# A change to a kernel

A Trainium2 kernel in Tile for eight cores. Each change is traced through the code before it is run; then its result is given, and at the end why.

## The inputs

From the reference program:

~~~python
kernel_name = 'mk_macaron_d2_jaxref_r8_e49966'
~~~

The reference program's inputs, by name, type and shape, before any split over the cores:

~~~text
L0_attn_x: bfloat16 [8, 512, 128]
L0_attn_w_qkv: bfloat16 [128, 384]
L0_attn_w_out: bfloat16 [128, 128]
L0_attn_b_out: bfloat16 [128]
L0_ffn_router_w: bfloat16 [8, 128]
L0_ffn_w_gate: bfloat16 [8, 128, 256]
L0_ffn_w_up: bfloat16 [8, 128, 256]
L0_ffn_w_down: bfloat16 [8, 256, 128]
L1_attn_W: bfloat16 [128, 384]
L1_attn_b: bfloat16 [384]
L1_ffn_U1: bfloat16 [128, 32]
L1_ffn_V1: bfloat16 [32, 512]
L1_ffn_b1: bfloat16 [512]
L1_ffn_U2: bfloat16 [512, 32]
L1_ffn_V2: bfloat16 [32, 128]
L1_ffn_b2: bfloat16 [128]
~~~

## The kernel

This version passes the check below. Parts that the changes do not touch are left out, as marked.

~~~python
import numpy as np
import ml_dtypes
import concourse.tile as tile
from concourse import mybir, bass
BF = mybir.dt.bfloat16
F32 = mybir.dt.float32
ACT = mybir.ActivationFunctionType
ALU = mybir.AluOpType
AX = mybir.AxisListType
PSUM = bass.MemoryType.PSUM
D = 128
NE = 8
H2 = 256
EPS = 1e-5
LO, HI = float(np.exp(-60.0)), float(np.exp(60.0))
ALL_OK = 8.0 * 128.0 * 68.0 - 0.5
class _Buf:
    def __init__(self, tag, make):
        self.tag, self.make, self.t, self.users = tag, make, None, []
    def __getitem__(self, k):
        return self.t[k]
class _Task:
    __slots__ = ("eng", "dur", "fn", "deps", "uses", "mode", "tab", "pri", "succ", "cp", "start", "end", "idx", "ndep", "rdy", "early", "stage", "cols", "load")
class _Plan:
    LAT = {"PE": 197, "DVE": 160, "ACT": 155, "POOL": 80, "DMA": 0, "NET": 0, "SP": 0}
    SELF = {"PE": 0, "DVE": 127, "ACT": 150, "POOL": 60, "DMA": 0, "NET": 1350, "SP": 0}
    def __init__(self, caps, tab=None):
        self.caps, self.tab, self.tasks, self.stage = caps, tab, [], ""
    def buf(self, tag, make):
        return _Buf(tag, make)
    def add(self, eng, dur, fn, deps=(), uses=(), mode=None, tab=None, pri=0):
        t = _Task()
        t.eng, t.dur, t.fn, t.uses, t.mode, t.tab, t.pri, t.stage, t.rdy = eng, dur, fn, list(uses), mode, tab, pri, self.stage, 0.0
        t.cols, t.load = None, 0
# ... lines 35 to 46 left out
    def lat(self, a, b):
        return self.SELF[a.eng] if a.eng == b.eng else self.LAT[a.eng]
    def run(self):
        ts = self.tasks
# ... lines 51 to 120 left out
    def emit(order):
        for t in order:
            for b in t.uses:
                if b.t is None:
                    b.t = b.make()
            if t.fn is not None:
                t.fn()
def input_shard_spec():
    return {"L0_attn_x": (("core_a", "core_b", "hbm"), None, None)}
def _tok():
    c = np.arange(512)
    return np.where(c < 256, 2 * (c % 128) + c // 128, c)
def kernel(tc, ins, outs):
# ... lines 134 to 139 left out
    ident = np.eye(128, dtype=np.float32).astype(bf)
    pp = np.arange(128)
    kmask = np.zeros((128, 8), np.float32)
    kmask[pp, (pp % 64) // 8] = 1.0
    mb = np.stack([np.where(pp[:, None] <= pp[None, :], 0.0, -1e30), np.where(pp[:, None] < pp[None, :], 0.0, -1e30)], 1)
    mb = mb.astype(bf)
    ind = np.kron(np.eye(4), np.ones((1, 128))).astype(bf)
# ... lines 147 to 150 left out
    d_ind = nc.inline_tensor(ind, "c_ind")
    x_d = ins["L0_attn_x"]
    out_d = outs[0]
    from contextlib import ExitStack
    with ExitStack() as es:
        cst = es.enter_context(tc.tile_pool(name="cst", bufs=1))
        wk = es.enter_context(tc.tile_pool(name="wk", bufs=2))
        pbig = es.enter_context(tc.tile_pool(name="pbig", bufs=2, space=PSUM))
        pgen = es.enter_context(tc.tile_pool(name="pgen", bufs=3, space=PSUM))
        pacc = es.enter_context(tc.tile_pool(name="pacc", bufs=1, space=PSUM))
        pdr = es.enter_context(tc.tile_pool(name="pdr", bufs=1, space=bass.MemoryType.DRAM))
        sy, gp, sc, v, te = nc.sync, nc.gpsimd, nc.scalar, nc.vector, nc.tensor
        O = {'m22': ('act', 'act', 'pool', 'pool'), 'm21': ('pool', 'pool', 'dve', 'pool'), 'ls': '00101100101011', 'ue22': '0110', 'ue10': '10000110', 'm11': ('act', 'dve', 'pool', 'pool'), 'ue20': '00110011', 'r21': True, 'ln': '01000001100011', 'r20': True, 'm20': ('dve', 'dve', 'dve', 'pool'), 'ue21': '1011', 'rs20': '1', 'oua': '000', 'q2': '1111', 'm10': ('dve', 'dve', 'dve', 'dve'), 'ue11': '00101100', 'r11': True, 'pa0': 20000, 'pa1': 20000, 'r10': True, 'nsp0': 1, 'rs10': '1', 'r22': False, 'ao': '110', 'tab0': 'exp', 'rs11': '0', 'pa2': 0, 'nsp2': 0, 'nsp1': 0, 'pad': 16, 'gb0': False, 'gb1': False, 'gb2': False, 'kz1': 'dpdpdddd', 'sp': {'qk0': -1000, 'l10': -2000, 'r11': -8000, 'a22': 2000, 'm22': -2000, 'f22': -8000, 'at1': -1000, 'r22': -1000, 'f11': -8000, 'ao0': 2000, 'qk1': -2000, 'r20': -1000, 'l21': -2000, 'ao2': -1000, 'w': 8000, 'r21': 4000, 'l30': -4000, 'r10': 4000, 'at0': -1000}, 'kz0': 'addadddd', 'pm1': 1000, 'pm0': 0, 'pm2': 0, 'th20': '0000'}
        P = _Plan({"big": 2, "gen": 3, "accL": 1, "accR": 1, "th": 3, "pexp": 8, "sil": 8, "hh": 8, "xg": 8, "tt": 4, "sm": 24, "xn": 4, "xT": 6, "ou": 2,
                   "on": 2, "oT": 2, "gt": 4, "ut": 8, "hg": 4, "p2": 4, "pc": 4}, O.get("tab0", "silu"))
        def ctile(shape, dt, name):
            return cst.tile(shape, dt, name=name)
        def load(eng, shape, dt, src, name):
            t = ctile(shape, dt, name)
            eng.dma_start(out=t[:], in_=src)
            return t
        x_src = [x_d[:, 0:256, :].rearrange("o (p j) d -> p (o j) d", j=2), x_d[:, 256:512, :].rearrange("o (j p) d -> p (o j) d", j=2)]
        xin = [load(sy, [128, 2, 128], BF, x_src[h], "xin%d" % h) for h in range(2)]
        idn = load(sc, [128, 128], BF, d_ident[:, :], "idn")
        rw = load(sc, [8, 128], BF, ins["L0_ffn_router_w"][:, :], "rw")
        sc.preload_act_table(ACT.Silu if O.get("tab0", "silu") == "silu" else ACT.Exp)
        g_src = ins["L0_ffn_w_gate"].rearrange("e d h -> d e h")
        u_src = ins["L0_ffn_w_up"].rearrange("e d h -> d e h")
        d_src = ins["L0_ffn_w_down"].rearrange("e (b p) d -> p e b d", b=2)
        wgs, wus, wds = {}, {}, {}
        for i, (a, b) in enumerate([(0, 2), (2, 4), (4, 8)]):
            tg = load(sy, [128, b - a, H2], BF, g_src[:, a:b], "wg%d" % i)
            tu = load(sy, [128, b - a, H2], BF, u_src[:, a:b], "wu%d" % i)
            td = load(sy, [128, b - a, 2, 128], BF, d_src[:, a:b], "wd%d" % i)
            for e in range(a, b):
                wgs[e], wus[e], wds[e] = tg[:, e - a], tu[:, e - a], td[:, e - a]
        wqkv = load(sy, [128, 384], BF, ins["L0_attn_w_qkv"][:, :], "wqkv")
        trg = load(sy, [128, 2, 512], BF, d_trig[:, :, :], "trg")
        kmk = load(sy, [128, 8], F32, d_kmask[:, :], "kmk")
        wo = ctile([128, 128], BF, "wo")
        wo_src = ins["L0_attn_w_out"].rearrange("(r b x) d -> b r x d", r=4, b=2)
# ... lines 192 to 206 left out
        def dma_at(t_ns, prev=[None]):
            t = P.add("DMA", 0, None, deps=[prev[0]])
            t.dur = 0
            if prev[0] is not None:
                t.dur = max(0, t_ns - prev_t[0])
            else:
                t.dur = t_ns
            prev[0], prev_t[0] = t, max(t_ns, prev_t[0])
            return t
# ... lines 216 to 219 left out
        D_late = dma_at(11500)
        def PE(cols, n, fn, deps, uses=(), mode=None, load=1, **k):
            t = P.add("PE", cols * 0.55 + 4 * n, fn, deps, uses, mode, **k)
            t.cols, t.load = cols, cols * load
            return t
        def DV(cols, fn, deps, uses=(), psum=True, extra=0, dur=None, **k):
            return P.add("DVE", dur if dur is not None else (65 + 1.04 * cols if psum else 65 + 0.52 * cols) + extra, fn, deps, uses, **k)
        def AC(cols, fn, deps, uses=(), tab=None, dur=None, **k):
            return P.add("ACT", dur or 51 + 0.833 * cols, fn, deps, uses, tab=tab, **k)
        def PO(dur, fn, deps, uses=(), **k):
            return P.add("POOL", dur, fn, deps, uses, **k)
        def ps(tag, shape, dt, name):
            pool, t = {"big": (pbig, "big"), "gen": (pgen, "gen")}[tag]
            return P.buf(tag, lambda: pool.tile(shape, dt, tag=t, name=name))
        ACC = pacc.tile([128, 512], F32, tag="acc", name="ACC")
        def half(side, a):
            o = 256 * (side == "R")
            return P.buf("acc" + side, lambda: ACC[:, o:o + 256].rearrange("p (a b) -> p a b", a=a))
        def sb(tag, shape, dt, name):
            def make():
                if tag not in ("sil", "gt", "hh", "ut", "pexp", "xg", "pc"):
                    return wk.tile(shape, dt, tag=name, name=name, bufs=P.caps[tag])
                if len(shape) == 3:
                    a, b = shape[1:]
                    return wk.tile([128, a * b], dt, tag=name, name=name, bufs=P.caps[tag])[:].rearrange("p (a b) -> p a b", a=a)
                a, b, c = shape[1:]
                return wk.tile([128, a * b * c], dt, tag=name, name=name, bufs=P.caps[tag])[:].rearrange("p (a b c) -> p a b c", a=a, b=b)
            return P.buf(tag, make)
        pre = [""]
        def one(shape, dt, name):
            nm = pre[0] + name
            return P.buf(None, lambda: cst.tile(shape, dt, name=nm))
# ... lines 252 to 256 left out
        R = ctile([128, 68], F32, "R")
        onef = ctile([128, 1], F32, "onef")
        PW = (256, 2, 128, 128)
# ... lines 260 to 265 left out
        K_one = PO(135, lambda: gp.memset(ones1[:], 1.0), [], pri=1e4)
        K_ein = PO(41, lambda: gp.memset(einv[:], float(np.exp(np.float64(-1.0)))), [], pri=1e4)
        K_onf = PO(30, lambda: gp.memset(onef[:], 1.0), [], pri=1e4)
        K_v2 = PO(31, lambda: gp.memset(V2a[:, :, 128:129], 1.0), [], pri=1e4)
        warm = ps("gen", [128, 512], F32, "warm")
        wt = None
        for i in range(O.get("nw", 26)):
            wt = PE(256, 0, lambda: te.matmul(warm[:, 0:256], lhsT=wz[:, 0:128], rhs=wz[:, 0:256], start=True, stop=True), [K_wz, wt], [warm],
                       pri=1e6 if i < 8 else -1e6)
        prw = ps("gen", [128, 8], BF, "prw")
        t = PE(8, 1, lambda: te.transpose(prw[:], rw[:], idn[0:8, 0:8]), [D_rw], [prw])
        T_rw = DV(8, lambda: v.tensor_copy(rwT[:], prw[:]), [t], [prw])
        lnc, gec = [0], [0]
        def opt(k, i, d="0"):
            o = O.get(k, "")
            return (o[i] if i < len(o) else d) == "1"
        fb = [None]
        def keep_warm(t, n=1):
            if fb[0] is not None and O.get("fl", 1):
                for _ in range(n * O.get("fl", 1)):
                    PE(256, 0, lambda: te.matmul(fb[0][:, 0], lhsT=wz[:, 0:128], rhs=wz[:, 0:256], start=False, stop=True, skip_group_check=True),
                          [t] + list(xs3[1][1].values()), [fb[0]], pri=-1e6)
        def stage(nm):
            P.stage = nm
            return True
        def layernorm(x, tx, js=(0, 1)):
            xn, xT = sb("xn", [128, 2, 128], BF, "xn"), sb("xT", [128, 256], BF, "xT")
            out = {}
            i = lnc[0]
            lnc[0] += 1
            for js_ in ([(j,) for j in js] if opt("ls", i) else [js]):
                n, j0 = len(js_), js_[0]
                st, mv = sb("sm", [128, 2, 6], F32, "st"), sb("sm", [128, 2, 2], F32, "mv")
                ve, rs = sb("sm", [128, 2], F32, "ve"), sb("sm", [128, 2], F32, "rs")
                pT = ps("gen", [128, 256], BF, "pT")
                def f(js=js_, st=st):
                    for j in js:
                        v.bn_stats(st[:, j, :], x[:, j, :])
                t1 = DV(0, f, [tx[j] for j in js_], [st, x], dur=202 * n)
                def f(js=js_, st=st, mv=mv):
                    for j in js:
                        v.bn_aggr(mv[:, j, :], st[:, j, :])
                t2 = DV(0, f, [t1], [st, mv], dur=75 * n)
                t3 = DV(0, lambda j0=j0, n=n, ve=ve, mv=mv: v.tensor_scalar(ve[:, j0:j0 + n], mv[:, j0:j0 + n, 1], EPS, None, ALU.add), [t2], [mv, ve], dur=70)
                t4 = PO(287 + 188 * n, lambda j0=j0, n=n, ve=ve, rs=rs: gp.tensor_tensor(rs[:, j0:j0 + n], ve[:, j0:j0 + n], nhalf[:, j0:j0 + n], ALU.pow),
                        [t3, K_nh], [ve, rs])
                tT = []
                for j in js_:
                    t5 = DV(0, lambda j=j, mv=mv, rs=rs: v.tensor_scalar(xn[:, j, :], x[:, j, :], mv[:, j, 0:1], rs[:, j:j + 1], ALU.subtract, ALU.mult),
                            [t4], [x, mv, rs, xn], dur=223 if lnc[0] <= 2 else 256)
                    tT.append(PE(128, 1, lambda j=j, pT=pT: te.transpose(pT[:, 128 * j:128 * j + 128], xn[:, j, :], idn[:]), [t5, D_idn], [xn, pT]))
                    keep_warm(tT[-1])
                sl = slice(128 * j0, 128 * j0 + 128 * n)
                if opt("ln", i):
                    t6 = AC(128 * n, lambda sl=sl, pT=pT: sc.copy(xT[:, sl], pT[:, sl]), tT, [pT, xT])
                else:
                    t6 = DV(0, lambda sl=sl, pT=pT: v.tensor_copy(xT[:, sl], pT[:, sl]), tT, [pT, xT], dur=65 + 66 * n)
                t6.early = t4
                for j in js_:
                    out[j] = t6
            return xT, out
        rex = []
        def route(xT, tx, js, on_act, after=None):
            n = len(js)
            lg = ps("gen", [128, n, 8], F32, "lg")
# ... lines 331 to 335 left out
            def f():
                for i, j in enumerate(js):
                    te.matmul(lg[:, i, :], lhsT=xT[:, 128 * j:128 * j + 128], rhs=rwT[:], start=True, stop=True)
# ... lines 339 to 347 left out
            def f():
                for i in range(n):
                    v.max(m8[:, i, :], ls[:, i, :])
# ... lines 351 to 353 left out
            def f():
                for i in range(n):
                    v.scalar_tensor_tensor(ww[:, i, :], ls[:, i, :], m8[:, i, 1:2], sg[:, i, :], ALU.is_ge, ALU.mult,
                                           accum_out=s1[:, i:i + 1])
# ... lines 358 to 360 left out
            def f():
                for i in range(n):
                    v.tensor_scalar(ge[:, i, :], ww[:, i, :], rc[:, i:i + 1], None, ALU.mult)
            t10 = DV(0, f, [t9], [ww, rc, ge], dur=133 * n)
            return ge, t10
        def spread(ge, tg, n, nm):
            W = 128 * n
            pg, gT, gB = ps("gen", [8, W], F32, "pgT"), one([8, W], BF, "gT" + nm), one([128, 8, W], BF, "gB" + nm)
            dr = pdr.tile([8, W], BF, name="dr" + pre[0] + nm)
            def f():
                for k in range(n):
                    te.matmul(pg[:, 128 * k:128 * k + 128], lhsT=ge[:, k, :], rhs=idn[:], start=True, stop=True)
            t = PE(W, n, f, [tg, D_idn], [pg, ge])
            t = DV(W, lambda: v.tensor_copy(gT[:], pg[:]), [t], [pg, gT])
            t = P.add("SP", 2300, lambda: sy.dma_start(out=dr[:], in_=gT[:]), [t], [gT])
            return gB, P.add("SP", 2300 + 6 * W, lambda: sy.dma_start(out=gB[:], in_=dr[:].unsqueeze(0).to_broadcast([128, 8, W])), [t], [gB])
        def wdep(k, e):
            return D_w[k, 0 if e < 2 else 1 if e < 4 else 2]
        def bank_start(deps, uses=()):
            return PE(512, 1, lambda: te.matmul(ACC[:], lhsT=wz[:, 0:128], rhs=wz[:], start=True, stop=False, skip_group_check=True),
                      [K_wz] + deps, uses)
        def half_zero(acc, deps):
            return DV(0, lambda: v.memset(acc[:], 0.0), deps, [acc], dur=290)
        def moe(x, xT, tx, ge, tg, js, nm, side="L", after=None, accdep=(), nsp=0, started=None, gB=None):
            n, j0 = len(js), js[0]
            W = 128 * n
            U = 512 // (2 * W)
            sl = slice(128 * j0, 128 * j0 + W)
            acc = half(side, 2)
            tl = None
            ta, td, tx = started, [], [tx[j] for j in js]
            after = after if isinstance(after, list) else [after]
            for p in range(4 // U):
                E0 = 2 * U * p
                mode = O.get("m" + nm, ("dve",) * 4)[p]
                split = p < nsp
                th = opt("th" + nm, p)
                split = split and not th
                s = sb("sil", [128, 2 * U, 2, W], BF, "sil")
                gt = sb("gt", [128, 2 * U, 2, W], BF, "gt") if split else None
                big = None if split or th else ps("big", [128, 2 * U, 2, W], F32, "gg")
                tgt = []
                for q in range(2):
                    dst = ps("gen", [128, U, 2, W], F32, "g") if split or th else big
                    def f(q=q, dst=dst, o=0 if split or th else U * q, E0=E0):
                        for i in range(U):
                            for b in range(2):
                                te.matmul(dst[:, o + i, b, :], lhsT=wgs[E0 + U * q + i][:, 128 * b:128 * b + 128], rhs=xT[:, sl], start=True, stop=True)
                    t = PE(512, 2 * U, f, tx + [wdep("g", E0 + U * q + U - 1)], [dst, xT])
                    if split:
                        t = DV(512, lambda q=q, dst=dst, gt=gt: v.tensor_copy(gt[:, U * q:U * q + U], dst[:]), [t], [dst, gt])
                    if th:
                        tn = sb("th", [128, U, 2, W], F32, "tn")
                        t = AC(512, lambda tn=tn, dst=dst: sc.activation(tn[:], dst[:], ACT.Tanh, scale=0.5), [t], [dst, tn], tab="exp")
                        t = DV(512, lambda q=q, tn=tn, dst=dst, s=s: v.scalar_tensor_tensor(s[:, U * q:U * q + U], tn[:], 1.0, dst[:], ALU.add, ALU.mult),
                               [t], [dst, tn, s])
                    tgt.append(t)
                if th:
                    ts = tgt
                else:
                    src = gt if split else big
                    ts = tl = AC(1024, lambda s=s, src=src: sc.activation(s[:], src[:], ACT.Silu), tgt + after, [s, src], tab="silu")
                    ts = [ts, ts]
                sca = 0.5 if th else 1.0
                pb, xg = ps("gen", [128, 2 * U, W], F32, "pb"), sb("xg", [128, 2 * U, W], BF, "xg")
                xb = lambda: xT[:, sl].unsqueeze(1).to_broadcast([128, 2 * U, W])
                def f(E0=E0, pb=pb):
                    for i in range(2 * U):
                        for k in range(n):
                            te.matmul(pb[:, i, 128 * k:128 * k + 128], lhsT=ge[:, k, E0 + i:E0 + i + 1].to_broadcast([128, 128]),
                                      rhs=idn[:], start=True, stop=True)
                if gB is None:
                    t1 = PE(512, 4, f, [tg, D_idn], [pb, ge])
                if gB is not None:
                    gs = lambda E0=E0: gB[0][:, E0:E0 + 2 * U, :]
                    if sca != 1.0:
                        tb = DV(512, lambda gs=gs, xg=xg, sca=sca: v.scalar_tensor_tensor(xg[:], gs(), sca, xb(), ALU.mult, ALU.mult), [gB[1]] + tx, [gB[0], xg, xT])
                    elif mode == "pool":
                        tb = PO(1110, lambda gs=gs, xg=xg: gp.tensor_tensor(xg[:], gs(), xb(), ALU.mult), [gB[1]] + tx, [gB[0], xg, xT])
                    else:
                        tb = DV(512, lambda gs=gs, xg=xg: v.tensor_tensor(xg[:], gs(), xb(), ALU.mult), [gB[1]] + tx, [gB[0], xg, xT], psum=False)
                elif mode == "dve":
                    tb = DV(512, lambda pb=pb, xg=xg, sca=sca: v.scalar_tensor_tensor(xg[:], pb[:], sca, xb(), ALU.mult, ALU.mult), [t1] + tx, [pb, xg, xT])
                else:
                    pc = sb("pc", [128, 2 * U, W], BF, "pc")
                    t1 = AC(512, lambda pb=pb, pc=pc, sca=sca: sc.activation(pc[:], pb[:], ACT.Copy, scale=sca), [t1], [pc, pb])
                    if mode == "pool":
                        tb = PO(1110, lambda pc=pc, xg=xg: gp.tensor_tensor(xg[:], pc[:], xb(), ALU.mult), [t1] + tx, [pc, xg, xT])
                    else:
                        tb = DV(512, lambda pc=pc, xg=xg: v.tensor_tensor(xg[:], pc[:], xb(), ALU.mult), [t1] + tx, [pc, xg, xT], psum=False)
                for q in range(2):
                    u, hh = ps("gen", [128, U, 2, W], F32, "u"), sb("hh", [128, U, 2, W], BF, "hh")
                    def f(q=q, u=u, xg=xg, E0=E0):
                        for i in range(U):
                            for b in range(2):
                                te.matmul(u[:, i, b, :], lhsT=wus[E0 + U * q + i][:, 128 * b:128 * b + 128], rhs=xg[:, U * q + i, :], start=True, stop=True)
                    t = PE(512, 2 * U, f, [tb, wdep("u", E0 + U * q + U - 1)], [u, xg])
                    tu, us = t, u
                    if split or opt("ue" + nm, 2 * p + q):
                        us = sb("ut", [128, U, 2, W], BF, "ut")
                        if opt("ue" + nm, 2 * p + q):
                            tu = AC(512, lambda u=u, us=us: sc.copy(us[:], u[:]), [t], [u, us])
                        else:
                            tu = DV(512, lambda u=u, us=us: v.tensor_copy(us[:], u[:]), [t], [u, us])
                    th = DV(512, lambda us=us, hh=hh, s=s, q=q: v.tensor_tensor(hh[:], us[:], s[:, U * q:U * q + U], ALU.mult),
                            [ts[q], tu], [us, hh, s], psum=us is u)
                    if ta is None:
                        ta = half_zero(acc, [t] + list(accdep))
                    def f(q=q, hh=hh, E0=E0):
                        for i in range(U):
                            e = E0 + U * q + i
                            for b in range(2):
                                for k in range(n):
                                    te.matmul(acc[:, k, :], lhsT=hh[:, i, b, 128 * k:128 * k + 128], rhs=wds[e][:, b, :],
                                              start=False, stop=(e == NE - 1 and b == 1), skip_group_check=True)
                    td.append(PE(512, 4, f, [ta, th, wdep("d", E0 + U * q + U - 1)] + td[-1:], [acc, hh]))
            xo = one([128, 2, 128], F32, "xm" + nm)
            res = {}
            for js_ in ([(j,) for j in js] if opt("rs" + nm, 0) else [js]):
                k, m = len(js_), js_[0]
                t = DV(128 * k, lambda k=k, m=m: v.tensor_tensor(xo[:, m:m + k], acc[:, m - j0:m - j0 + k], x[:, m:m + k], ALU.add), td, [acc, x, xo])
                for j in js_:
                    res[j] = t
            return xo, res, tl
        def ffn(x, tx, xT, tT, js, nm, dst=None, after=None):
            xo = one([128, 2, 128], F32, nm) if dst is None else dst
            res = {}
            for j in js:
                hf = ps("big", [128, 4, 128], F32, "hf")
                hg = sb("hg", [128, 4, 128], BF, "hg")
                acc = ps("gen", [128, 128], F32, "facc")
                t = PE(512, 1, lambda hf=hf: te.matmul(hf[:], lhsT=b1[:], rhs=idt[:], start=True, stop=False, skip_group_check=True),
                       [D_late, tT[j].early], [hf], load=0)
                def f(j=j, hf=hf):
                    for q in range(4):
                        te.matmul(hf[:, q, :], lhsT=W1[:, q, :], rhs=xT[:, 128 * j:128 * j + 128], start=False, stop=True, skip_group_check=True)
                t = PE(512, 4, f, [t, tT[j], T_W1], [hf, xT])
                keep_warm(t, 2)
                after = AC(512, lambda hf=hf, hg=hg: sc.activation(hg[:], hf[:], ACT.Gelu_apprx_tanh), [t, after], [hg, hf], tab="gelu")
                t0 = PE(128, 1, lambda acc=acc: te.matmul(acc[:], lhsT=ones1[:], rhs=b22[:], start=True, stop=False, skip_group_check=True),
                        [T_b22, t], [acc], load=0)
                def f(hg=hg, acc=acc):
                    for q in range(4):
                        te.matmul(acc[:], lhsT=hg[:, q, :], rhs=W2[:, q, :], start=False, stop=(q == 3), skip_group_check=True)
                t0 = PE(512, 4, f, [t0, after, T_W2], [acc, hg])
                keep_warm(t0)
                res[j] = DV(128, lambda j=j, acc=acc: v.tensor_tensor(xo[:, j, :], acc[:], x[:, j, :], ALU.add), [t0, tx[j]], [acc, x, xo])
            return xo, res, after
        J2 = (0, 1)
        xi = [P.buf(None, lambda h=h: xin[h]) for h in range(2)]
        n1 = [stage("l1%d" % h) and layernorm(xi[h], {j: D_x0 if h == 0 else D_x1 for j in J2}) for h in range(2)]
        g1 = [stage("r1%d" % h) and route(*n1[h], J2, O.get("r1%d" % h, False)) for h in range(2)]
        K_vz = []
        for i in range(4):
            def f(i=i):
                gp.memset(Vz[:, i], 0.0)
                gp.memset(Vz[:, i, :, 8:16], 1.0)
                gp.memset(Vz[:, i, :, 56:64], 1.0)
            K_vz.append(PO(790, f, [n1[h][1][j].early for h in range(2) for j in J2] + K_vz[-1:]))
        t = bank_start([])
        m1 = [stage("m1%d" % h) and moe(xi[h], *n1[h], *g1[h], J2, "1%d" % h, "LR"[h], after=list(rex), started=t) for h in range(2)]
        xs1 = [m[:2] for m in m1]
        wqr = ctile([128, 2, 16, 2, 4], BF, "wqr")
        wsrc = wqkv[:, 0:256].rearrange("p (t h a b) -> p t h a b", t=2, h=16, a=2)
        def f():
            for t in range(2):
                gp.tensor_scalar(wqr[:, t, :, 0, :], wsrc[:, t, :, 1, :], -1.0, 0.0, ALU.mult, ALU.add)
                gp.tensor_copy(wqr[:, t, :, 1, :], wsrc[:, t, :, 0, :])
        T_wqr = PO(760, f, [D_late])
        bo2, b22 = ctile([1, 2, 128], BF, "bo2"), ctile([1, 128], BF, "b22")
        def f():
            for j in range(2):
                gp.tensor_copy(bo2[:, j, :], bo[:])
        T_bo2 = PO(460, f, [D_late])
        T_b22 = PO(260, lambda: gp.tensor_scalar(b22[:], b2[:], 0.5, 0.0, ALU.mult, ALU.add), [D_late])
        qT = [one([128, 256], BF, "qT%d" % h) for h in range(2)]
        kz = [one([128, 8, 256], BF, "kz%d" % h) for h in range(2)]
        def qkv1(h, xT, tx):
            c0 = 256 * h
            kr = one([128, 256], BF, "kr%d" % h)
            tk, tq = [], None
            for t in (1, 0):
                pq = ps("gen", [128, 2, 256], F32, "pq")
                tt = sb("tt", [128, 2, 256], BF, "tt")
                def f(t=t, pq=pq):
                    te.matmul(pq[:, 0, :], lhsT=wqkv[:, 128 * t:128 * t + 128], rhs=xT[:], start=True, stop=True)
                    te.matmul(pq[:, 1, :], lhsT=wqr[:, t].rearrange("p h a b -> p (h a b)"), rhs=xT[:], start=True, stop=True)
                t1 = PE(512, 2, f, [tx[0], tx[1], T_wqr, D_late], [pq, xT])
                t2 = DV(512, lambda tt=tt, pq=pq: v.tensor_tensor(tt[:], pq[:], trg[:, :, c0:c0 + 256], ALU.mult), [t1, D_late], [tt, pq])
                dst = qT[h] if t == 0 else kr
                t3 = DV(256, lambda tt=tt, dst=dst: v.tensor_tensor(dst[:], tt[:, 0, :], tt[:, 1, :], ALU.add), [t2], [tt, dst], psum=False)
                if t == 1:
                    for m in (0, 4, 1, 5, 2, 6, 3, 7):
# ... lines 554 to 564 left out
            def f():
                for j in range(2):
                    te.matmul(pv[:, j], lhsT=xT[:, 128 * j:128 * j + 128], rhs=wqkv[:, 256:384], start=True, stop=True)
            t1 = PE(256, 2, f, [tx[0], tx[1], D_late], [pv, xT])
            def f():
                for j in range(2):
                    v.tensor_copy(Vz[:, 2 * h + j].rearrange("p g (a x) -> p g a x", a=2)[:, :, :, 0:8], pv[:, j])
# ... lines 572 to 574 left out
        def attn_pair(ch, kh, m, acc, halves, qk, ta, after):
# ... lines 576 to 580 left out
            FILL = O.get("fill%d" % ("%d%d" % (qh, js[0]) != "00"), 2) * (1 if W == 256 else 2)
            for rp in range(2):
                big = ps("big", [128, 2, len(kts), W], F32, "sb")
                p = sb("pexp", [128, 2, len(kts), W], BF, "pexp")
                mk = 4 * rp + m
                def f(mk=mk, big=big):
                    for i, kt in enumerate(kts):
                        for rr in range(2):
                            te.matmul(big[:, rr, i, :], lhsT=kz[kt // 2][64 * rr:64 * rr + 64, mk, 128 * (kt % 2):128 * (kt % 2) + 128],
                                      rhs=qT[qh][64 * rr:64 * rr + 64, q0:q0 + W], start=True, stop=True)
# ... lines 591 to 595 left out
            def f():
                for i, kt in enumerate(kts):
                    for r in range(4):
                        te.matmul(acc[32 * r:32 * r + 32, b, 0:W], lhsT=Vz[:, kt, 2 * r + b, 32 * mp:32 * mp + 32],
                                  rhs=pe[r % 2][:, r // 2, i, :], start=False, stop=True, skip_group_check=True)
            t3 = PE(512, 4, f, ts + [ta] + [qk[k // 2][2] for k in kts], halves + pe, mode="col")
            def f():
                for i in range(FILL):
                    te.matmul(acc[0:32, b, 0:W], lhsT=wz[:, 0:32], rhs=wz[:, 0:W], start=False, stop=True, skip_group_check=True)
            if FILL:
                PE(W * FILL, 0, f, [t1, ta], halves, mode="col", pri=-1e6)
            return after, t3
        rcs = []
        def attn_out(ch, ci, acc, halves, td):
            h, js = ch
            q0 = 128 * js[0]
            ou, on, oT = sb("ou", [128, 2, 256], BF, "ou"), sb("on", [128, 2, 128], BF, "on"), sb("oT", [128, 256], BF, "oT")
            rc = R[:, 32 * h:32 * h + 32].rearrange("p (j g) -> p j g", j=2)
            xo = one([128, 2, 128], F32, "xa%d" % ci)
            x = xs1[h][0]
            res = {}
            for js_ in ([(j,) for j in js] if opt("ao", ci) else [js]):
                n, j0 = len(js_), js_[0]
                sl = slice(128 * j0, 128 * (j0 + n))
                al = slice(128 * j0 - q0, 128 * (j0 + n) - q0)
                jl = slice(j0, j0 + n)
                pn, pT, po = ps("gen", [128, 2, 2, 8, 2, 8], BF, "pn"), ps("gen", [128, 256], BF, "poT"), ps("gen", [128, 2, 128], F32, "po")
                if opt("oua", ci):
                    t1 = AC(256 * n, lambda sl=sl, al=al: sc.copy(ou[:, :, sl], acc[:, :, al]), td, [ou] + halves)
                else:
                    t1 = DV(256 * n, lambda sl=sl, al=al: v.tensor_copy(ou[:, :, sl], acc[:, :, al]), td, [ou] + halves)
                def f(js=js_, pn=pn):
                    for j in js:
                        for b in range(2):
                            te.transpose(pn[:, j, b], ou[:, b, 128 * j:128 * j + 128], idn[:])
                t2 = PE(256 * n, 2 * n, f, [t1], [pn, ou])
                vw = lambda pn=pn: pn[:].rearrange("p j b g s d -> p j (b g) s d")
                t3 = DV(0, lambda jl=jl, vw=vw: v.reciprocal(rc[:, jl], vw()[:, jl, :, 1, 0]), [t2], [pn], dur=65 + 133 * n)
                rcs.append(t3)
                t4 = DV(128 * n, lambda jl=jl, vw=vw, n=n: v.tensor_tensor(on[:, jl].rearrange("p j (g d) -> p j g d", d=8), vw()[:, jl, :, 0, :],
                                                                          rc[:, jl].unsqueeze(3).to_broadcast([128, n, 16, 8]), ALU.mult), [t3], [on, pn])
                def f(js=js_, pT=pT):
                    for j in js:
                        te.transpose(pT[:, 128 * j:128 * j + 128], on[:, j, :], idn[:])
                t5 = PE(128 * n, n, f, [t4], [pT, on])
                t6 = DV(0, lambda sl=sl, pT=pT: v.tensor_copy(oT[:, sl], pT[:, sl]), [t5], [oT, pT], dur=65 + 66 * n)
                t0 = PE(128 * n, 1, lambda po=po, jl=jl, n=n: te.matmul(po[:, jl, :], lhsT=ones1[:], rhs=bo2[:, 0:n, :], start=True, stop=False, skip_group_check=True),
                        [T_bo2, t4], [po], load=0)
                def f(js=js_, po=po):
                    for j in js:
                        te.matmul(po[:, j, :], lhsT=oT[:, 128 * j:128 * j + 128], rhs=wo[:], start=False, stop=True, skip_group_check=True)
                t7 = PE(128 * n, n, f, [t6, t0], [po, oT])
                t = DV(128 * n, lambda po=po, jl=jl: v.tensor_tensor(xo[:, jl], po[:, jl], x[:, jl], ALU.add), [t7] + [xs1[h][1][j] for j in js_], [po, xo, x])
                for j in js_:
                    res[j] = t
            return xo, res
        silu1 = [m1[0][2], m1[1][2]]
        n2 = [stage("l2%d" % h) and layernorm(*xs1[h]) for h in range(2)]
        qk = [stage("qk%d" % h) and qkv1(h, *n2[h]) for h in range(2)]
        CH = [(0, (0, 1)), (1, (0,)), (1, (1,))]
        xs2, n3, ge3 = [], [], []
        prev = silu1
        for ci, ch in enumerate(CH):
            two = len(ch[1]) == 2
            stage("at%d" % ci)
            if two:
                halves = [half("L", 1), half("R", 1)]
                acc = ACC[:].rearrange("p (a b) -> p a b", a=2)
                ta = bank_start(list(xs1[0][1].values()) + list(xs1[1][1].values()), halves)
            else:
                acc = half("L", 2)
# ... lines 667 to 688 left out
        def f():
            te.transpose(pu[:, 0, :], U1[:], idn[:])
            for q in range(4):
                te.transpose(pu[:, 1 + q, :], U2[:, q, :], idn[:])
        t1 = PE(640, 5, f, [D_late], [pu])
        t2 = DV(640, lambda: v.tensor_copy(uT[:], pu[:]), [t1], [pu], psum=False)
        t3 = PE(512, 1, lambda: te.matmul(pw[:], lhsT=uT[:, 0, :], rhs=V1[:], start=True, stop=True), [t2], [pw])
        T_W1 = DV(512, lambda: v.tensor_copy(W1[:], pw[:].rearrange("p (f d) -> p f d", f=4)), [t3], [pw])
        def f():
            for q in range(4):
                te.matmul(pw2[:, q, :], lhsT=uT[:, 1 + q, :], rhs=V2[:], start=True, stop=True)
# ... lines 700 to 702 left out
        for ci, (h, js) in enumerate(CH):
# ... lines 704 to 711 left out
        xs3 = [m[:2] for m in m2]
# ... lines 713 to 715 left out
        def f():
            for t in range(2):
                te.transpose(pw3[:, t, :], W1a[:, 128 * t:128 * t + 128], idn[:])
        t1 = PE(256, 2, f, [D_late], [pw3])
        t2 = DV(0, lambda: v.tensor_copy(wT[:], pw3[:]), [t1], [pw3], dur=198)
        def f():
            te.matmul(pw4[:, 0:128], lhsT=wT[:, 0, :], rhs=wT[:, 1, :], start=True, stop=True)
            te.matmul(pw4[:, 128:129], lhsT=wT[:, 1, :], rhs=bqc[:], start=True, stop=True)
        t3 = PE(140, 2, f, [t2, D_late], [pw4])
# ... lines 725 to 728 left out
        def proj2(h, js, xT5, t5):
            q2 = one([128, 256], BF, "q2_%d%d" % (h, js[0]))
            for j in js:
# ... lines 732 to 736 left out
                if opt("q2", t, "1"):
                    tq2[t] = AC(128, lambda pq=pq, sl=sl: sc.activation(q2[:, sl], pq[:], ACT.Identity, bias=qb[:, 0:1]), [t1, T_qb], [pq, q2])
                else:
                    tq2[t] = DV(128, lambda pq=pq, sl=sl: v.tensor_scalar(q2[:, sl], pq[:], qb[:, 0:1], None, ALU.add), [t1, T_qb], [pq, q2], extra=60)
                keep_warm(t1)
                pv = ps("gen", [128, 128], F32, "pv2")
                def f(pv=pv, sl=sl):
                    te.matmul(pv[:], lhsT=ones1[:], rhs=bv[:], start=True, stop=False)
                    te.matmul(pv[:], lhsT=xT5[:, sl], rhs=W1a[:, 256:384], start=False, stop=True)
                t1 = PE(256, 2, f, [t5[j], D_late], [pv, xT5])
                tv2[t] = DV(128, lambda t=t, pv=pv: v.tensor_copy(V2a[:, t, 0:128], pv[:]), [t1, K_v2], [pv])
        def keys2(t):
            return 2 if t < 2 else t + 1
        def mask2(t, kt):
            return 0 if kt == t or t == 1 else 1 if t == 0 else None
        def attn2(h, js, x4, tx4, ci, after):
            xo = one([128, 2, 128], F32, "xb%d" % ci)
            res = {}
            for j in js:
                t = 2 * h + j
                n = keys2(t)
                sl = slice(128 * j, 128 * j + 128)
                big = ps("big", [128, 4, 128], F32, "s2")
                p2 = sb("p2", [128, 4, 128], BF, "p2")
                def mm(kts, j=j, t=t, sl=sl, big=big):
                    for kt in kts:
                        te.matmul(big[:, kt, :], lhsT=x5[kt][0][:, 128 * (kt % 2):128 * (kt % 2) + 128], rhs=q2s[t][:, sl], start=True, stop=mask2(t, kt) is None)
                        if mask2(t, kt) is not None:
                            te.matmul(big[:, kt, :], lhsT=idn[:], rhs=mkb[:, mask2(t, kt), :], start=False, stop=True)
                ts = [PE(128 * (n + 1), n + 1, lambda mm=mm, n=n: mm(range(n)), [tq2[t], D_late] + [x5[k][1] for k in range(n)],
                         [big, q2s[t]] + [x5[k][0] for k in range(n)])]
                keep_warm(ts[0], 2)
                after = AC(128 * n, lambda p2=p2, big=big, n=n: sc.activation(p2[:, 0:n], big[:, 0:n], ACT.Exp, scale=scd),
                           ts + [after], [p2, big], tab="exp")
                po = ps("gen", [128, 130], F32, "po2")
                def f(n=n, po=po, p2=p2):
                    for kt in range(n):
                        te.matmul(po[:, 0:129], lhsT=p2[:, kt, :], rhs=V2a[:, kt, 0:129], start=(kt == 0), stop=(kt == n - 1))
                t1 = PE(129 * n, n, f, [after] + [tv2[k] for k in range(n)], [po, p2])
                r2 = R[:, 64 + t:65 + t]
                t2 = DV(0, lambda po=po, r2=r2: v.reciprocal(r2, po[:, 128:129]), [t1], [po], dur=75)
                rcs.append(t2)
                res[j] = DV(0, lambda po=po, r2=r2, j=j: v.scalar_tensor_tensor(xo[:, j, :], po[:, 0:128], r2, x4[:, j, :], ALU.mult, ALU.add),
                            [t2, tx4[j]], [po, xo, x4], dur=260)
            return xo, res, after
        def final(ci):
            if ci == 0:
                return P.buf(None, lambda: fin[0][:].rearrange("p (j d) -> p j d", j=2))
            class _One:
                t = fin[ci + 1]
                tag, users = None, []
                def __getitem__(self, k):
                    return fin[ci + 1][:]
            return _One()
        fb[0] = half("L", 1)
        x4s, gel = [], m2[-1][2]
        for ci, (h, js) in enumerate(CH):
            stage("l4%d" % ci)
            l = layernorm(*xs3[ci], js)
            stage("f1%d" % ci)
            a, b, gel = ffn(*xs3[ci], *l, js, "xf%d" % ci, after=gel)
            x4s.append((a, b))
        ex2 = gel
        x6s = []
        for ci, (h, js) in enumerate(CH):
            stage("l5%d" % ci)
            l = layernorm(*x4s[ci], js)
            stage("pj%d" % ci)
            proj2(h, js, *l)
            stage("a2%d" % ci)
            a, b, ex2 = attn2(h, js, *x4s[ci], ci, ex2)
            x6s.append((a, b))
        gel = ex2
        fts = []
        for ci, (h, js) in enumerate(CH):
            stage("l6%d" % ci)
            l = layernorm(*x6s[ci], js)
            stage("f2%d" % ci)
            _, b, gel = ffn(*x6s[ci], *l, js, "", dst=final(ci), after=gel)
            fts.append(list(b.values()))
        ind, junk, cnt = ctile([128, 68], F32, "ind"), ctile([128, 68], F32, "junk"), ctile([128, 1], F32, "cnt")
        t1 = DV(0, lambda: v.tensor_scalar(ind[:], R[:], LO, None, ALU.is_ge), rcs, dur=100)
        t2 = DV(0, lambda: v.scalar_tensor_tensor(junk[:], R[:], HI, ind[:], ALU.is_le, ALU.mult, accum_out=cnt[:]), [t1], dur=150)
        t3 = DV(0, lambda: v.tensor_copy(fin[1][:], cnt[:].to_broadcast([128, 2])), [t2], dur=70)
        nb = None
        for ci in range(3):
            k = len(fts[ci])
            nb = P.add("NET", 730 * k + (400 if ci == 0 else 0), None, fts[ci] + [nb])
            P.add("NET", 1556 if ci == 0 else 780, None, [nb])
        for t in P.tasks:
            t.pri += O.get("sp", {}).get(t.stage, 0)
        for i, d in O.get("pp", {}).items():
            if i < len(P.tasks):
                P.tasks[i].pri += d
        order = P.run()
        E_ = mybir.EngineType
        with tc.manual_schedule(engines={E_.PE, E_.Activation, E_.DVE, E_.Pool}):
            P.emit(order)
        def softmax_rows(S, n, scale, nm):
            mx, nb = sb("sm", [128, 1], F32, "zmx"), sb("sm", [128, 1], F32, "znb")
            p = sb("p2", [128, 4, 128], BF, "zp")
            pT, p2 = ps("gen", [128, 4, 128], BF, "zpT"), sb("p2", [128, 4, 128], BF, "zp2")
            P.add("DVE", 1, lambda: v.reduce_max(mx[:], S, axis=AX.X), (), [mx])
            P.add("DVE", 1, lambda: v.tensor_scalar(nb[:], mx[:], -scale, None, ALU.mult), (), [mx, nb])
            P.add("ACT", 1, lambda: sc.activation(p[:].rearrange("p a b -> p (a b)")[:, 0:128 * n], S, ACT.Exp, bias=nb[:], scale=scale), (), [p, nb])
            def f():
                for kt in range(n):
                    te.transpose(pT[:, kt, :], p[:, kt, :], idn[:])
            P.add("PE", 1, f, (), [pT, p])
            P.add("DVE", 1, lambda: v.tensor_copy(p2[:, 0:n], pT[:, 0:n]), (), [pT, p2])
            return p2
        def attn1_exact(h):
            xo = one([128, 2, 128], F32, "xa%d" % h)
            for j in range(2):
                on = sb("on", [128, 128], BF, "zon")
                for m in range(4):
                    for r in range(4):
                        S = pgen.tile([128, 512], F32, tag="gen", name="zS")
# ... lines 855 to 860 left out
                        po = pgen.tile([128, 16], F32, tag="gen", name="zpo")
# ... lines 862 to 864 left out
                        rc = wk.tile([128, 1], F32, name="zrc", bufs=4)
# ... lines 866 to 870 left out
                pT = pgen.tile([128, 128], BF, tag="gen", name="zoT")
                te.transpose(pT[:], on[:], idn[:])
                oT = wk.tile([128, 128], BF, name="zo2", bufs=2)
                v.tensor_copy(oT[:], pT[:])
                po = pgen.tile([128, 128], F32, tag="gen", name="zpx")
# ... lines 876 to 882 left out
        def attn2_exact(h, x4, out):
            for j in range(2):
                t = 2 * h + j
                n = keys2(t)
                S = pgen.tile([128, 4, 128], F32, tag="gen", name="zS")
# ... lines 888 to 895 left out
                po = pgen.tile([128, 130], F32, tag="gen", name="zpo")
                for kt in range(n):
                    te.matmul(po[:, 0:129], lhsT=p2[:, kt, :], rhs=V2a[:, kt, 0:129], start=(kt == 0), stop=(kt == n - 1))
                rc = wk.tile([128, 1], F32, name="zrc", bufs=4)
# ... lines 900 to 902 left out
        def gather(pieces):
            with tc.collective(replica_groups=[list(range(8))], shared_outs=[every[i][:] for i in pieces], sems=len(pieces)) as cc:
                for i, sem in zip(pieces, cc.sems):
                    inc = cc.remote_dma_broadcast_einops(every[i][:], fin[i][:], remote_sem=sem,
                                                          repeat="R p f -> S p R f" if i < 2 else "R (p a) f -> S p R (a f)", sizes={} if i < 2 else {"a": 2})
                    cc.wait_inc(sem, inc, acquire=[every[i][:]])
            sy.dma_start(out=out_d[:, 0:256, :].rearrange("r (p j) d -> p r (j d)", j=2), in_=every[0][:])
            for t in (2, 3):
                sy.dma_start(out=out_d[:, 128 * t:128 * t + 128, :].rearrange("r (p a) d -> p r (a d)", a=2), in_=every[t][:])
        gather((0, 1, 2, 3))
        flag, tot = ctile([1, 1], mybir.dt.int32, "flag"), ctile([128, 1], F32, "tot")
        pf = pgen.tile([1, 1], F32, tag="gen", name="pf")
# ... lines 915 to 919 left out
        with tc.If(rv > 0):
            PAD = O.get("pad", 0)
            fast, pre[0], O, fb[0] = P, "z_", {}, None
            P = _Plan(fast.caps)
# ... lines 924 to 933 left out
            for h in range(2):
# ... lines 935 to 938 left out
                xb.t = cst.tile([128, 2, 128], F32, name="z_xb%d" % h)
# ... lines 940 to 954 left out
~~~

## The check

Each version is built for the chip and then run in the instruction-level simulator with its race detector on. The run must end, and the outputs must be finite and agree with the reference within bounds. A version can fail by a data race, a semaphore race, a deadlock, NaN or inf, wrong values, a read of memory that it has not written, or a refusal by the build. The simulator fills memory that was never written with NaN and refuses most reads of bytes that still belong to an earlier tile. Tile gives a tile its slot at its first write; tiles of one tag take their slots in the order in which the code first writes them, while other ready work may be reordered; a deadlock over slots is found when the kernel is built. The race detector takes semaphore waits and drains, with what follows from them, as order. Queue order serves between TensorE's matmuls and transposes, except in the row-tile case below; on another engine it does not order a compute instruction's write after an earlier compute instruction's read, whatever the distance. It also counts as data races, when nothing orders them, two engines on one PSUM bank and 32-partition quadrant, reads included; two matmuls from different row tiles of one tiling mode into one bank and quadrant; and two Pool instructions in which different Q7 cores both read or both write the same 16 partitions, the cores being counted from each operand's start partition. A wait on an engine's compute instruction covers its earlier compute instructions. Most reads of SBUF or PSUM bytes last written under another tensor's name are refused, padding included.

## Change 1, to the kernel above

~~~diff
--- before.py
+++ after.py
@@ -279,7 +279,7 @@
         def opt(k, i, d="0"):
             o = O.get(k, "")
             return (o[i] if i < len(o) else d) == "1"
-        fb = [None]
+        fb, gates, scores = [None], [], []
         def keep_warm(t, n=1):
             if fb[0] is not None and O.get("fl", 1):
                 for _ in range(n * O.get("fl", 1)):
@@ -414,6 +414,8 @@
                         t = AC(512, lambda tn=tn, dst=dst: sc.activation(tn[:], dst[:], ACT.Tanh, scale=0.5), [t], [dst, tn], tab="exp")
                         t = DV(512, lambda q=q, tn=tn, dst=dst, s=s: v.scalar_tensor_tensor(s[:, U * q:U * q + U], tn[:], 1.0, dst[:], ALU.add, ALU.mult),
                                [t], [dst, tn, s])
+                    if big is not None:
+                        gates.append(t)
                     tgt.append(t)
                 if th:
                     ts = tgt
@@ -482,7 +484,7 @@
                 for j in js_:
                     res[j] = t
             return xo, res, tl
-        def ffn(x, tx, xT, tT, js, nm, dst=None, after=None):
+        def ffn(x, tx, xT, tT, js, nm, dst=None, after=None, hold=()):
             xo = one([128, 2, 128], F32, nm) if dst is None else dst
             res = {}
             for j in js:
@@ -490,7 +492,7 @@
                 hg = sb("hg", [128, 4, 128], BF, "hg")
                 acc = ps("gen", [128, 128], F32, "facc")
                 t = PE(512, 1, lambda hf=hf: te.matmul(hf[:], lhsT=b1[:], rhs=idt[:], start=True, stop=False, skip_group_check=True),
-                       [D_late, tT[j].early], [hf], load=0)
+                       [D_late, tT[j].early] + list(hold), [hf], load=0)
                 def f(j=j, hf=hf):
                     for q in range(4):
                         te.matmul(hf[:, q, :], lhsT=W1[:, q, :], rhs=xT[:, 128 * j:128 * j + 128], start=False, stop=True, skip_group_check=True)
@@ -633,7 +635,7 @@
                 t3 = DV(0, lambda jl=jl, vw=vw: v.reciprocal(rc[:, jl], vw()[:, jl, :, 1, 0]), [t2], [pn], dur=65 + 133 * n)
                 rcs.append(t3)
                 t4 = DV(128 * n, lambda jl=jl, vw=vw, n=n: v.tensor_tensor(on[:, jl].rearrange("p j (g d) -> p j g d", d=8), vw()[:, jl, :, 0, :],
-                                                                          rc[:, jl].unsqueeze(3).to_broadcast([128, n, 16, 8]), ALU.mult), [t3], [on, pn])
+                                                                          vw()[:, jl, :, 1, :], ALU.divide), [t2], [on, pn])
                 def f(js=js_, pT=pT):
                     for j in js:
                         te.transpose(pT[:, 128 * j:128 * j + 128], on[:, j, :], idn[:])
@@ -765,6 +767,7 @@
                             te.matmul(big[:, kt, :], lhsT=idn[:], rhs=mkb[:, mask2(t, kt), :], start=False, stop=True)
                 ts = [PE(128 * (n + 1), n + 1, lambda mm=mm, n=n: mm(range(n)), [tq2[t], D_late] + [x5[k][1] for k in range(n)],
                          [big, q2s[t]] + [x5[k][0] for k in range(n)])]
+                scores.append(ts[0])
                 keep_warm(ts[0], 2)
                 after = AC(128 * n, lambda p2=p2, big=big, n=n: sc.activation(p2[:, 0:n], big[:, 0:n], ACT.Exp, scale=scd),
                            ts + [after], [p2, big], tab="exp")
@@ -776,8 +779,8 @@
                 r2 = R[:, 64 + t:65 + t]
                 t2 = DV(0, lambda po=po, r2=r2: v.reciprocal(r2, po[:, 128:129]), [t1], [po], dur=75)
                 rcs.append(t2)
-                res[j] = DV(0, lambda po=po, r2=r2, j=j: v.scalar_tensor_tensor(xo[:, j, :], po[:, 0:128], r2, x4[:, j, :], ALU.mult, ALU.add),
-                            [t2, tx4[j]], [po, xo, x4], dur=260)
+                res[j] = DV(0, lambda po=po, j=j: v.scalar_tensor_tensor(xo[:, j, :], po[:, 0:128], po[:, 128:129], x4[:, j, :], ALU.divide, ALU.add),
+                            [t1, tx4[j]], [po, xo, x4], dur=260)
             return xo, res, after
         def final(ci):
             if ci == 0:
@@ -794,7 +797,7 @@
             stage("l4%d" % ci)
             l = layernorm(*xs3[ci], js)
             stage("f1%d" % ci)
-            a, b, gel = ffn(*xs3[ci], *l, js, "xf%d" % ci, after=gel)
+            a, b, gel = ffn(*xs3[ci], *l, js, "xf%d" % ci, after=gel, hold=gates)
             x4s.append((a, b))
         ex2 = gel
         x6s = []
@@ -812,7 +815,7 @@
             stage("l6%d" % ci)
             l = layernorm(*x6s[ci], js)
             stage("f2%d" % ci)
-            _, b, gel = ffn(*x6s[ci], *l, js, "", dst=final(ci), after=gel)
+            _, b, gel = ffn(*x6s[ci], *l, js, "", dst=final(ci), after=gel, hold=scores)
             fts.append(list(b.values()))
         ind, junk, cnt = ctile([128, 68], F32, "ind"), ctile([128, 68], F32, "junk"), ctile([128, 1], F32, "cnt")
         t1 = DV(0, lambda: v.tensor_scalar(ind[:], R[:], LO, None, ALU.is_ge), rcs, dur=100)
~~~

### Trace

1. The diff, hunk by hunk.
   - `fb, gates, scores = [None], [], []`: adds two Python lists and no memory.
   - `moe`: `gates.append(t)` runs where `big is not None`. It touches no tile.
   - `ffn` signature: adds `hold=()`.
   - `ffn` bias matmul: `list(hold)` joins its dependencies. This matmul first writes a "big" PSUM slot.
   - `attn_out` t4: the second operand changes from `rc` (SBUF, part of R) to `vw()[:, jl, :, 1, :]` (PSUM, tile `pn`). The op goes from mult to divide and the dependency from t3 to t2.
   - `attn2`: `scores.append(ts[0])`.
   - `attn2` result: the pointer scalar changes from `r2` (SBUF) to `po[:, 128:129]` (PSUM), with divide, and the dependency goes from t2 to t1.
   - `f1` and `f2`: pass `hold=gates` and `hold=scores`.

2. Can `gates` contain a task that comes later than the holder? `m2` is complete before `xs3 = [m[:2] for m in m2]`, and `f1` is built after that line. So `list(hold)` copies only tasks already in the plan. The gates are the gate matmuls of stages m1 and m2. With `nsp0`, `nsp1` and `nsp2`, stage 1 of h=0 has p=0 split when the option key applies. In that case `big` is None, and the task is simply not appended. An edge from an earlier task to a later one closes no cycle among the plan's dependencies.

3. Does the hold upset the two "big" slots? Each gate matmul writes its `gg` tile, which Silu frees by reading. The `hf` tile of f1 is now first written after every `gg` tile's matmuls. For the first chunk, `hf` waits on matmuls that precede it in code order, and none of those waits on `hf`: m2 consumes attention and route results. For the last chunk the same list is used. The hold of f2 lists four score matmuls, t=0, 1, 2, 3, one per (h, j) in CH. All of them come from a5-level work built before stage l6, and l6 depends on attn2 results. The edges run forward. The body of `run` is partly left out, so the chosen order itself is not shown, but no printed dependency turns back.

4. In the fallback branch `moe` may run again and append new-plan tasks to `gates`. Its later `ffn` calls sit in left-out, unchanged lines, so they cannot pass the new keyword `hold`. They get `()`, and no old-plan task enters the new plan by this route.

5. Is `t` at `gates.append(t)` the intended task? With `big` set, both `split` and `th` are false, so neither reassignment of `t` runs. `t` is the PE task of that q. For n=2, U=1 and p runs over 0..3, which gives two appends per unsplit p. For n=1, W=128 and U=2, so p runs over 0..1, again with two appends each. The appended task is a matmul in every trip.

6. Now attn2's result. Inputs are `po[:, 0:128]` as the tensor, `po[:, 128:129]` as a [128,1] scalar, and `x4[:, j, :]` in SBUF. Does this take two tensor inputs from PSUM? The Trainium skill (PSUM) allows a VectorE instruction at most one tensor input from PSUM and says that pointer scalars do not count. One tensor and one pointer remain, so that rule is kept. Both are fp32 in the same PSUM tile and both start at partition 0. The scalar was written by t1's matmuls over columns 0:129, and `[t1, tx4[j]]` waits for t1. Column 128 is the sum against the ones column set by K_v2. The arithmetic is po divided by the sum, plus x4, which is the old value up to rounding.

7. Is dropping t2 as a dependency harmful? `r2` is still written by the reciprocal and read through `rcs` by the range check. Both DVE reads of `po` come after the same matmul, and these two reads of `po` on one engine conflict over nothing. `po` is in the uses of both tasks. This part is clean.

8. attn_out's bytes in `pn`. Its shape is [128, 2, 2, 8, 2, 8], BF. The transposes write `pn[:, j, b]`, 128 columns each: 8 groups by 2 by 8. Row s=0 holds values and s=1 holds the sums. The old reciprocal read only `[:, jl, :, 1, 0]`; the new operand reads all eight d of s=1. Are those written, and equal? The transpose writes all 128 columns of each (j, b). `gp.memset(Vz[:, i, :, 8:16], 1.0)` and `56:64` put eight ones columns per head, so all eight sums are equal and written. For an unsplit js=(0,1), n=2 would give [128, 2, 16, 8] for each operand. For a one-tile slice, n=1 gives [128, 1, 16, 8]. These match the `on` view. t2 remains as the wait for the transposes.

9. Which memories does t4 now read? `pn` comes from `ps("gen", ...)`, which allocates from `pgen`, a pool with `space=PSUM`. In `v.tensor_tensor(on..., vw()[:, jl, :, 0, :], vw()[:, jl, :, 1, :], ALU.divide)` both inputs are full tensor access patterns. Neither is a [P, 1] scalar, and `tensor_tensor` is not one of the two-instruction pairs that the skill exempts. Earlier, the second input was `rc`, a view of R from `ctile`, in SBUF.
   Does some line move one of them to SBUF? `vw` is only a rearrange of `pn[:]`, and no copy intervenes. So there are two PSUM tensor inputs, every time `attn_out` runs: CH has three entries, all of them on the main path.

10. The consequence. The skill's PSUM page says that a VectorE instruction given two PSUM tensor inputs reads the second as zeros and that the chip reports no error. On the chip the divisor would be zero and the quotient inf or NaN, spreading through `on`, the transposes and `xo`. The same breach is an operand combination that the hardware rules do not allow, which a builder's operand check can refuse before anything runs. The printed lines do not show whether the build looks at it.
    Other printed VectorE tensor operations with a PSUM input pair it with SBUF: `us` or `u` with `s`, `pq` with `trg`, `acc` with `x`, `pb` with `xT`, `dst` with `tn`. None shows two PSUM tensors accepted.

11. Is ALU.divide legal? The skill's VectorE page says that the engine has hardware iterative-divide operations, used by Reciprocal. It does not say whether `tensor_tensor` or `scalar_tensor_tensor` takes a divide. This stays open and is of lower weight.

12. Weighing. The holds, the dropped waits and the pointer-scalar form close. The certain fault is t4's two PSUM tensor inputs, on every schedule. A build refusal would be met first; without one, a zero divisor would give inf or NaN if the simulator follows the chip. A simulator that reads both inputs faithfully and takes the divide that step 11 leaves open would pass it, since the arithmetic is right. The forecast is a refusal by the build over t4's operands, with non-finite values as the next likeliest result.

Verdict before the run: the build refuses it (chance of passing: 14 in 100).

### Result

The version was refused by the build.

~~~text
AssertionError: tensor_tensor: in0 and in1 cannot both be in PSUM; an instruction reads at most one non-scalar input from PSUM (copy one to SBUF first)
~~~

## Why change 1 failed

Another version passed the same check. Against the failing version (the hunks that bear on the fault; 3 others are left out):

~~~diff
--- before.py
+++ after.py
@@ -635,7 +636,7 @@
                 t3 = DV(0, lambda jl=jl, vw=vw: v.reciprocal(rc[:, jl], vw()[:, jl, :, 1, 0]), [t2], [pn], dur=65 + 133 * n)
                 rcs.append(t3)
                 t4 = DV(128 * n, lambda jl=jl, vw=vw, n=n: v.tensor_tensor(on[:, jl].rearrange("p j (g d) -> p j g d", d=8), vw()[:, jl, :, 0, :],
-                                                                          vw()[:, jl, :, 1, :], ALU.divide), [t2], [on, pn])
+                                                                          rc[:, jl].unsqueeze(3).to_broadcast([128, n, 16, 8]), ALU.mult), [t3], [on, pn])
                 def f(js=js_, pT=pT):
                     for j in js:
                         te.transpose(pT[:, 128 * j:128 * j + 128], on[:, j, :], idn[:])
~~~

The message names `tensor_tensor` with `in0` and `in1` both in PSUM. Change 1 rewrote t4 in `attn_out`: the first input stayed `vw()[:, jl, :, 0, :]`, and the second became `vw()[:, jl, :, 1, :]` in place of `rc[:, jl].unsqueeze(3).to_broadcast([128, n, 16, 8])`. `vw` only rearranges `pn[:]`, and `pn` comes from `ps("gen", ...)`, whose pool `pgen` is opened with `space=PSUM`. Both inputs are therefore full tensors in PSUM. The builder's assertion fires when the closure t4 is called during emission, so no program results.

In the passing kernel the same line was protected by `rc`, a view of `R`, which `ctile` places in SBUF. The deciding rule stands in the message, at most one non-scalar input from PSUM per instruction; the Trainium skill's page on PSUM states it too and exempts pointer scalars.

The repair's printed hunk restores `rc` with `ALU.mult` and the dependency on t3. That removes the operand, so it is a cure and not a silenced check. In the divide of `attn2`, `po[:, 128:129]` was a pointer scalar beside one PSUM tensor, which this message does not cover.

The trace in hindsight. Step 9 decided it, by following `vw` to `pn` and `pn` to `pgen`; step 10 foresaw the operand check. One slip is in step 3: "four score matmuls, t=0, 1, 2, 3" are four `scores` entries, but each is a task of several matmuls (four for t=0, 1 and 2, five for t=3, masks included), so the entries are tasks. Another is in step 2: the printed m1 calls of `moe` pass no `nsp`, whose default is 0, so no p of stage m1 is split there. Step 2 also rested on the left-out lines that build `m2`, step 3 partly on the left-out body of `run`, and step 4 on left-out calls of `ffn`. The result settles the doubt of step 10 whether the build looks at the operands. It does not settle step 11: no passing version shown uses `ALU.divide`, so its legality is not run. The build stopped before anything ran, and the repair's other hunks are not printed.

To carry over. When a change swaps a VectorE `tensor_tensor` operand for another view, trace both inputs to their pools, since at most one full tensor may be in PSUM; a [P, 1] pointer scalar does not count.
